# A change to a kernel

A Trainium2 kernel in raw Bass for eight cores. Each change is traced through the code before it is run; then its result is given, and at the end why.

## The inputs

From the reference program:

~~~python
kernel_name = 'mk_prb_d1_jaxref_2048_b23f8f'
def setup_inputs(seed: int = 0):
    np.random.seed(seed)
    _w = jnp.asarray
    def _L0_attn_setup():
        import jax, jax.numpy as jnp
        import numpy as np
        B, T, HID = (2, 2048, 2048)
        H, KV, D = (32, 8, 64)
        G = H // KV
        WINDOW = 256
        THETA = 10000.0
        def _rotate_half(u):
            u1, u2 = (u[..., :D // 2], u[..., D // 2:])
            return jnp.concatenate([-u2, u1], axis=-1)
        key = jax.random.key(seed)
        ks = jax.random.split(key, 10)
        s_in = 1.0 / np.sqrt(HID)
        s_o = 1.0 / np.sqrt(H * D)
        return {'x': jax.random.normal(ks[0], (B, T, HID), jnp.float32), 'Wq': jax.random.normal(ks[1], (HID, H * D), jnp.float32) * s_in, 'bq': jax.random.normal(ks[2], (H * D,), jnp.float32) * 0.01, 'Wk': jax.random.normal(ks[3], (HID, KV * D), jnp.float32) * s_in, 'bk': jax.random.normal(ks[4], (KV * D,), jnp.float32) * 0.01, 'Wv': jax.random.normal(ks[5], (HID, KV * D), jnp.float32) * s_in, 'bv': jax.random.normal(ks[6], (KV * D,), jnp.float32) * 0.01, 'Wo': jax.random.normal(ks[7], (H * D, HID), jnp.float32) * s_o, 'bo': jax.random.normal(ks[8], (HID,), jnp.float32) * 0.01, 'sinks': jax.random.normal(ks[9], (H,), jnp.float32) * 0.1}
    _L0_attn_in = _L0_attn_setup()
    def _L0_ffn_setup():
        import jax, jax.numpy as jnp
        import numpy as np
        EPS = 1e-05
        def _quant_weight(w):
            scale = jnp.mean(jnp.abs(w)) + EPS
            wq = jnp.clip(jnp.round(w / scale), -1.0, 1.0)
            return (wq, scale)
        def _quant_act(x):
            s = jnp.max(jnp.abs(x), axis=-1, keepdims=True) / 127.0 + EPS
            xq = jnp.clip(jnp.round(x / s), -128.0, 127.0)
            return (xq, s)
        def _qlinear(x, w):
            wq, ws = _quant_weight(w)
            xq, xs = _quant_act(x)
            y = jnp.einsum('bsi,oi->bso', xq, wq)
            return y * xs * ws
        key = jax.random.key(seed)
        k1, k2, k3, k4 = jax.random.split(key, 4)
        H, I = (2048, 8192)
        x = jax.random.normal(k1, (4, 4096, H), dtype=jnp.float32)
        w_gate = jax.random.normal(k2, (I, H), dtype=jnp.float32) * (1.0 / np.sqrt(H))
        w_up = jax.random.normal(k3, (I, H), dtype=jnp.float32) * (1.0 / np.sqrt(H))
        w_down = jax.random.normal(k4, (H, I), dtype=jnp.float32) * (1.0 / np.sqrt(I))
        return {'x': x, 'w_gate': w_gate, 'w_up': w_up, 'w_down': w_down}
    _L0_ffn_in = _L0_ffn_setup()
    _d = {
        "L0_attn_x": _L0_attn_in["x"],
        "L0_attn_Wq": _L0_attn_in["Wq"],
        "L0_attn_bq": _L0_attn_in["bq"],
        "L0_attn_Wk": _L0_attn_in["Wk"],
        "L0_attn_bk": _L0_attn_in["bk"],
        "L0_attn_Wv": _L0_attn_in["Wv"],
        "L0_attn_bv": _L0_attn_in["bv"],
        "L0_attn_Wo": _L0_attn_in["Wo"],
        "L0_attn_bo": _L0_attn_in["bo"],
        "L0_attn_sinks": _L0_attn_in["sinks"],
        "L0_ffn_w_gate": _L0_ffn_in["w_gate"],
        "L0_ffn_w_up": _L0_ffn_in["w_up"],
        "L0_ffn_w_down": _L0_ffn_in["w_down"],
    }
    _x0 = _d["L0_attn_x"]
    _d["L0_attn_x"] = jax.random.normal(jax.random.fold_in(jax.random.key(seed), 1), (8, 2048, 2048), dtype=_x0.dtype)
    del _x0
    return _d
~~~

## The kernel

This version passes the check below. Parts that the changes do not touch are left out, as marked.

~~~python
import numpy as np
import ml_dtypes
import concourse.bass as bass
import concourse.mybir as mybir
from concourse.bass_utils import run_bass_kernel_spmd
from contextlib import ExitStack
F32 = mybir.dt.float32
BF16 = mybir.dt.bfloat16
F8 = mybir.dt.float8e4
AX = mybir.AxisListType.X
AF = mybir.ActivationFunctionType
OP = mybir.AluOpType
C23 = 12582912.0
NEG = -1.0e30
E = 2048; HD = 2048; KVD = 512; D = 64; H = 32; NKV = 8; GQ = 4; II = 8192
# ... lines 16 to 41 left out
def build_nc(T):
    c = Ctx()
    c.T = T
    c.TCN = T // 128
# ... lines 46 to 52 left out
    c.x_d = din("x", [T, E])
# ... lines 54 to 66 left out
    c.xnh_d = scrd("xnh_sp", [2, 128, 8192], BF16)
    c.xnl_d = scrd("xnl_sp", [2, 128, 8192], BF16)
# ... lines 69 to 74 left out
    def gsb(name, shape, dt):
        return c.ges.enter_context(nc.sbuf_tensor(name, shape, dt))
    c.sem = lambda name: c.ges.enter_context(nc.semaphore(name))
    class DQ:
        def __init__(self, name, nslots):
            self.sems = [c.sem(f"{name}{i}") for i in range(nslots)]
            self.tot = [0] * nslots
        def inc(self, inst, slot=0):
            inst.then_inc(self.sems[slot], 16)
            self.tot[slot] += 16
            return (slot, self.tot[slot])
        def wait(self, eng, mark):
            eng.wait_ge(self.sems[mark[0]], mark[1])
# ... lines 88 to 90 left out
    c.idb_t = gsb("idb_t", [128, 128], BF16)
# ... lines 92 to 98 left out
    c.phz = c.sem("phz")
# ... lines 100 to 106 left out
def _attn(c):
    nc, blk, T, TCN = c.nc, c.blk, c.T, c.TCN
    cur = [(nc.sbuf_base + 31) // 32 * 32]
    def at(name, shape, dt, nbytes, off=None):
        if off is None:
            off = cur[0]
            cur[0] += (nbytes + 31) // 32 * 32
        return nc.alloc_sbuf_tensor_at(name, shape, dt, offset=off)
    xnh = at("xnh", [128, 2 * 8192], BF16, 32768)
    xnl = at("xnl", [128, 2 * 8192], BF16, 32768)
# ... lines 117 to 129 left out
    wL = [at(f"wL{i}", [128, 2048], BF16, 4096) for i in range(2)]
    qs = [at(f"qs{i}", [128, 512], F32, 2048) for i in range(2)]
    rb = [at(f"rb{i}", [128, 512], F32, 2048) for i in range(2)]
    rt2 = at("rt2", [128, 512], F32, 2048)
# ... lines 134 to 141 stand in the diff
    xn = [at(f"xn{i}", [128, E], F32, 8192) for i in range(2)]
    xhb = [at(f"xhb{i}", [128, E], BF16, 4096) for i in range(2)]
    xlb = [at(f"xlb{i}", [128, E], BF16, 4096) for i in range(2)]
    xqb = at("xqb", [128, E], BF16, 4096)
    stx = [at(f"stx{i}", [128, E], BF16, 4096) for i in range(2)]
    sth = at("sth", [128, E], BF16, 4096, o_kv[1])
    stl = at("stl", [128, E], BF16, 4096, o_kv[1] + 4096)
# ... lines 149 to 160 left out
    pln = [es1.enter_context(nc.psum_tensor(f"pln{i}", [128, 1024], BF16))
# ... lines 162 to 166 left out
    pP = psm("pP", [128, 1024])
    pf = [psm("pfq0", [128, 512]), psm("pfq1", [128, 512])]
    qC = c.DQ("qC", 1); qX = c.DQ("qX", 3); qW = c.DQ("qW", 2)
    qXs = c.DQ("qXs", 2); qNs = c.DQ("qNs", 2); qXr = c.DQ("qXr", 2)
# ... lines 171 to 178 stand in the diff
    s_hi = c.sem("s_hi"); v_fin = c.sem("v_fin"); p_car = c.sem("p_car")
    t_s = c.sem("t_s"); v_mx = c.sem("v_mx"); s_ex = c.sem("s_ex")
    v_rc = c.sem("v_rc"); p_nm = c.sem("p_nm"); t_t = c.sem("t_t")
    s_ph = c.sem("s_ph"); v_pl = c.sem("v_pl"); t_av = c.sem("t_av")
    s_oh = c.sem("s_oh"); v_ol = c.sem("v_ol")
    v_z1 = c.sem("v_z1"); s_z1 = c.sem("s_z1")
    mk = {}
# ... lines 186 to 211 left out
    NPRE = len(jobs)
# ... lines 213 to 256 left out
    for j, (h, kind, i, ch) in enumerate(jobs):
# ... lines 258 to 260 left out
    widx = {w: n for n, w in enumerate(wblk)}
# ... lines 262 to 268 left out
    def unit(U):
        h, r = U // 128, U % 128
        b, tl = r // 8, r % 8
        t = 8 * h + tl
# ... lines 273 to 287 stand in the diff
                if i >= 2:
                    eng.wait_ge(v_wl, i - 1)
                mk["w", i] = qW.inc(eng.dma_start(
                    out=wst[i % 2][:],
                    in_=c.wqkv_d[w_src(n), :, hf * 1024:(hf + 1) * 1024]), i % 2)
        def load_trig(h, ch):
            qT.inc(eng.dma_start(out=cosT[:, ch * 512:(ch + 1) * 512],
                                 in_=c.cos_d[:, (2 * h + ch) * 512:
                                             (2 * h + ch + 1) * 512]), ch)
# ... lines 297 to 329 stand in the diff
        def load_z(n):
            if n >= 2:
                m = n - 2
# ... lines 333 to 336 left out
            src = (c.wg_d, c.wu_d)[n // 64][(n % 64) // 2, :,
                                            (n % 2) * 2048:(n % 2 + 1) * 2048]
            mk["z", n] = qZ.inc(eng.dma_start(out=wsb[n % 2][:], in_=src), n % 2)
        load_w(6)
        for G in range(0, NG):
            for n in wsplit.get(G - 1, []):
                if n + 1 < NW:
                    load_w(n + 1)
            for j in jend.get(G - 1, []):
                h, kind, i, ch = jobs[j]
# ... lines 347 to 351 left out
            for j in jend.get(G - 3, []):
                h, kind, i, ch = jobs[j]
# ... lines 354 to 357 left out
            if U is not None and U % 4 == 3:
                h, b, tl, t, nk = unit(U)
# ... lines 360 to 368 left out
            if U is not None and U >= 128:
# ... lines 370 to 372 left out
                elif U - 128 + 1 < 128:
                    load_z(U - 128 + 1)
    @blk.vector
    def _(eng):
        nown = [0]
        def done(ins):
            nown[0] += 1
            ins.then_inc(v_own, 1)
        def own():
            eng.wait_ge(v_own, nown[0])
        eng.memset(c.eps_t[:], 1e-5)
        qC.wait(eng, mk["consts"])
# ... lines 385 to 405 stand in the diff
                              op1=OP.mult).then_inc(v_xn, 1)
            eng.wait_ge(v_xn, t + 1)
            done(eng.tensor_reduce(out=mv[:, 4:5], in_=xn[t % 2][:], axis=AX, op=OP.max,
                                   apply_absolute_value=True))
            own()
            done(eng.tensor_scalar(out=c.xs_all[:, t:t + 1], in0=mv[:, 4:5],
                                   scalar1=1.0 / 127.0, scalar2=1e-5, op0=OP.mult,
# ... lines 413 to 435 stand in the diff
                sc = 0.125 if wblk[n][1] == "Q" else 1.0
                sl = slice(hf * 1024, (hf + 1) * 1024)
                eng.wait_ge(s_wh, i + 1)
                eng.scalar_tensor_tensor(out=wL[n % 2][:, sl], in0=wst[i % 2][:],
                                         scalar=sc, in1=wH[n % 2][:, sl], op0=OP.mult,
                                         op1=OP.subtract, reverse1=False).then_inc(v_wl, 1)
        def rot(j):
            h, kind, i, ch = jobs[j]
            if kind == "V":
                eng.wait_ge(t_job, j + 1)
                if j >= 2:
                    eng.wait_ge(s_hi, j - 1)
                    eng.wait_ge(v_fin, j - 1)
                bsl = bvB[:, i * 128:(i + 1) * 128].unsqueeze(1).broadcast_to([128, 4, 128])
                eng.tensor_tensor(out=rb[j % 2][:].rearrange("p (t x) -> p t x", t=4),
                                  in0=pf[j % 2][:].rearrange("p (t x) -> p t x", t=4),
                                  in1=bsl, op=OP.add).then_inc(v_r, 1)
                eng.wait_ge(v_r, j + 1)
                eng.memset(smt[0][:, 7:8], 0.0).then_inc(v_jf, 1)
                return
            k = qk_idx[j]
            eng.wait_ge(t_rt, k + 1)
            qT.wait(eng, mk["trig", h, ch])
            if j >= 1:
                eng.wait_ge(v_r, j)
            eng.tensor_tensor(out=rt2[:], in0=pf[j % 2][:],
                              in1=sinT[:, ch * 512:(ch + 1) * 512],
                              op=OP.mult).then_inc(v_jf, 1)
            eng.wait_ge(v_jf, j + 1)
            eng.wait_ge(p_cos, k + 1)
            eng.tensor_tensor(out=rb[j % 2][:], in0=rb[j % 2][:], in1=rt2[:],
                              op=OP.add).then_inc(v_r, 1)
        def job_out(j):
            h, kind, i, ch = jobs[j]
            if kind == "Q":
                hi, lo = qH[i % 2], qL[i % 2]
            elif kind == "K":
                hi, lo = kH[i % 2], kL[i % 2]
            else:
                hi, lo = vH[i % 2], vL[i % 2]
            sl = slice(ch * 512, (ch + 1) * 512)
            eng.wait_ge(s_hi, j + 1)
# ... lines 478 to 502 stand in the diff
            eng.wait_ge(s_ph, U + 1)
            eng.tensor_tensor(
                out=ptL[U % 2][:].rearrange("p (h x) -> p h x", h=2)[:, :, c0:384],
# ... lines 506 to 508 left out
        def row_max(U):
            h, b, tl, t, nk = unit(U)
# ... lines 511 to 513 left out
            if tl < 2:
# ... lines 515 to 534 left out
        for G in range(-1, NG):
            pu, ns = prev_u(G), next_s(G)
# ... lines 537 to 545 left out
            for j in jend.get(G - 2, []):
                job_out(j)
            for n in wsplit.get(G, []):
                w_lo(n)
            if ns is not None and G in G_PRE:
                row_max(ns)
                recips(ns)
            U = unit_of(G)
            if U is not None and U >= 128 and U % 2 == 1:
                n = U - 128
                qZ.wait(eng, mk["z", n])
                eng.tensor_reduce(out=c.wsum[:, n:n + 1], in_=wsb[n % 2][:], axis=AX,
                                  op=OP.add, apply_absolute_value=True).then_inc(v_z1, 1)
        for k in range(2):
            qO.wait(eng, mk["o", NU // 4 - 2 + k])
        eng.memset(c.dum[:, 1:2], 0.0).then_inc(c.phz, 1)
    @blk.scalar
    def _(eng):
# ... lines 564 to 603 stand in the diff
            for hf in range(2):
                i = 2 * n + hf
                sc = 0.125 if wblk[n][1] == "Q" else 1.0
                qW.wait(eng, mk["w", i])
                eng.activation(out=wH[n % 2][:, hf * 1024:(hf + 1) * 1024],
                               in_=wst[i % 2][:], func=AF.Copy, bias=0.0,
                               scale=sc).then_inc(s_wh, 1)
        def q_in(j):
            h, kind, i, ch = jobs[j]
            if kind == "V":
                return
            k = qk_idx[j]
            bias = c.bq_t[:, i:i + 1] if kind == "Q" else c.bk_t[:, i:i + 1]
            eng.wait_ge(t_job, j + 1)
            if j >= 2 and j - 2 in qk_idx:
                eng.wait_ge(t_rt, qk_idx[j - 2] + 1)
                eng.wait_ge(p_cos, qk_idx[j - 2] + 1)
            eng.activation(out=qs[j % 2][:], in_=pf[j % 2][:], func=AF.Identity,
                           bias=bias, scale=1.0).then_inc(s_qs, 1)
        def job_hi(j):
            h, kind, i, ch = jobs[j]
            sl = slice(ch * 512, (ch + 1) * 512)
            eng.wait_ge(v_r, j + 1)
            if kind == "Q":
                hi = qH[i % 2]
                n = 128 * h + 8 * (i - 1)
                if n > 0:
                    eng.wait_ge(t_s, n)
            else:
                hi = (kH if kind == "K" else vH)[i % 2]
                if h == 0 and i == 1:
                    for r in range(2):
                        qNs.wait(eng, mk["ns", TCN - 1, r])
                n = 128 * h + 32 * (i - 1)
                if n > 0:
                    eng.wait_ge(t_s if kind == "K" else t_av, n)
                if h == 1 or i >= 2:
                    eng.wait_ge(p_car, min(i - 1, 4) if h == 0 else 4)
# ... lines 642 to 669 stand in the diff
            eng.wait_ge(t_t, U + 1)
            if U >= 2:
                eng.wait_ge(t_av, U - 1)
            eng.activation(
                out=ptH[U % 2][:].rearrange("p (h x) -> p h x", h=2)[:, :, c0:384],
                in_=pP[:].rearrange("p (h x) -> p h x", h=2)[:, :, c0:384],
                func=AF.Copy, bias=0.0, scale=1.0).then_inc(s_ph, 1)
        def exps(U):
            h, b, tl, t, nk = unit(U)
# ... lines 679 to 682 left out
            for hd in range(2):
                eng.activation(out=pb[U % 2][:, hd * 392 + c0:hd * 392 + 385],
                               in_=pS[U % 2][:, hd * 512 + c0:hd * 512 + 385],
                               func=AF.Exp, bias=smt[U % 2][:, hd:hd + 1], scale=1.0,
                               accum_out=smt[U % 2][:, 2 + hd:3 + hd]).then_inc(s_ex, 1)
        def o_hi(U):
            k = (U // 4) % 2
            eng.wait_ge(t_av, U + 1)
            if U >= 8 and U % 4 == 0:
                qO.wait(eng, mk["o", U // 4 - 2])
            eng.activation(out=oH[k][:, (U % 4) * 128:(U % 4 + 1) * 128],
                           in_=pP[:, 0:128],
                           func=AF.Copy, bias=0.0, scale=1.0).then_inc(s_oh, 1)
        for G in range(-1, NG):
            pu, ns = prev_u(G), next_s(G)
# ... lines 698 to 705 left out
            for j in jend.get(G - 1, []):
                job_hi(j)
            for n in wsplit.get(G, []):
                w_hi(n)
            if ns is not None and G in G_PRE:
                exps(ns)
            U = unit_of(G)
            if U is not None and U >= 128 and U % 2 == 0:
                n = U - 128
                qZ.wait(eng, mk["z", n])
                eng.activation(out=wsb[n % 2][:], in_=wsb[n % 2][:], func=AF.Abs,
                               bias=0.0, scale=1.0,
                               accum_out=c.wsum[:, n:n + 1]).then_inc(s_z1, 1)
        eng.activation(out=c.dum[:, 0:1], in_=c.eps_t[:], func=AF.Copy, bias=0.0,
                       scale=0.0).then_inc(c.phz, 1)
    @blk.gpsimd
    def _(eng):
# ... lines 723 to 729 stand in the diff
            if j not in qk_idx:
                return
            h, kind, i, ch = jobs[j]
            eng.wait_ge(s_qs, qk_idx[j] + 1)
            if j >= 2:
                eng.wait_ge(s_hi, j - 1)
                eng.wait_ge(v_fin, j - 1)
            qT.wait(eng, mk["trig", h, ch])
            eng.tensor_tensor(out=rb[j % 2][:], in0=qs[j % 2][:],
                              in1=cosT[:, ch * 512:(ch + 1) * 512],
                              op=OP.mult).then_inc(p_cos, 1)
        def carry(j):
            h, kind, i, ch = jobs[j]
            if h != 0 or ch != 1 or kind == "Q":
# ... lines 744 to 749 left out
            for dst, src in pr:
                ins = eng.tensor_copy(out=dst[:, i * 256:(i + 1) * 256],
                                      in_=src[i % 2][:, 768:1024])
            if kind == "V":
                ins.then_inc(p_car, 1)
# ... lines 755 to 766 stand in the diff
            for hd in range(2):
                sl = slice(hd * 392 + c0, hd * 392 + 384)
                eng.wait_ge(v_rc, 2 * U + hd + 1)
                eng.tensor_scalar(out=pb[U % 2][:, sl], in0=pb[U % 2][:, sl],
                                  scalar1=smt[U % 2][:, 4 + hd:5 + hd], scalar2=None,
                                  op0=OP.mult).then_inc(p_nm, 1)
        for G in range(-1, NG):
            ns = next_s(G)
            if ns is not None and G not in G_PRE:
                norm(ns)
            for j in jend.get(G, []):
                cos_part(j)
            if ns is not None and G in G_PRE:
                norm(ns)
            if G == 0:
                for j in range(NPRE):
                    carry(j)
            for j in jend.get(G - 3, []):
                carry(j)
        eng.memset(c.dum[:, 2:3], 0.0).then_inc(c.phz, 1)
# ... lines 787 to 812 stand in the diff
                j = pend.pop(0)[0]
                eng.wait_ge(s_qs, qk_idx[j] + 1)
                eng.matmul(pf[j % 2][:], c.RT_t[:], qs[j % 2][:], start=True,
                           stop=True).then_inc(t_rt, 1)
        def job_begin(j):
            h, kind, i, ch = jobs[j]
            n = widx[h, kind, i]
            if ch == 0:
                eng.wait_ge(s_wh, 2 * n + 2)
                eng.wait_ge(v_wl, 2 * n + 2)
# ... lines 823 to 830 stand in the diff
            h, kind, i, ch = jobs[j]
            wi = widx[h, kind, i] % 2
            if kind == "V":
                tl, r = k // 48, k % 48
                kt, ps = r // 3, r % 3
                w = (wL if ps == 1 else wH)[wi][:, kt * 128:(kt + 1) * 128]
                o = ch * 8192 + kt * 512 + tl * 128
                x = (xnl if ps == 2 else xnh)[:, o:o + 128]
                return eng.matmul(pf[j % 2][:, tl * 128:(tl + 1) * 128], x, w,
# ... lines 840 to 842 left out
            o = ch * 8192 + kt * 512
            x = (xnl if ps == 1 else xnh)[:, o:o + 512]
            return eng.matmul(pf[j % 2][:], w, x, start=(k == 0), stop=(k == 47))
        state = [0, 0]
        def fill(ticks, stop_at):
            while ticks > 0 and state[0] < stop_at:
# ... lines 849 to 854 left out
                for k in range(state[1], state[1] + n):
                    ins = job_mm(j, k)
                ticks -= n * per
                state[1] += n
                if state[1] == tot:
                    ins.then_inc(t_job, 1)
# ... lines 861 to 865 left out
            rope()
            for p in pend:
                p[1] -= 1
# ... lines 869 to 887 stand in the diff
            c0 = (3 - nk) * 128
            need = jpos[h, "Q", b, tl // 4]
# ... lines 890 to 897 stand in the diff
                eng.wait_ge(s_ex, 2 * (U - 2) + 2)
            for ps in range(3):
                for hd in range(2):
                    rows = slice(hd * 64, hd * 64 + 64)
                    q = (qL if ps == 2 else qH)[b % 2][rows, tl * 128:(tl + 1) * 128]
# ... lines 903 to 905 left out
                    st = ps == 0
                    if h == 1 and tl < 2:
                        w = 256 - tl * 128
                        eng.matmul(pS[U % 2][:, o:o + w], q,
                                   kc[rows, g * 256 + tl * 128:(g + 1) * 256],
                                   start=st, stop=False)
# ... lines 912 to 917 left out
            for hd in range(2):
# ... lines 919 to 922 left out
                ins = eng.matmul(pS[U % 2][:, o + 256:o + 384], c.idb_t[:],
                                 mask2[:, 128:256], start=False, stop=True)
            ins.then_inc(t_s, 1)
        def transp(U):
            h, b, tl, t, nk = unit(U)
            for hd in (1, 0):
# ... lines 929 to 931 left out
                for kc in range(3 - nk, 3):
                    ins = eng.transpose(
# ... lines 934 to 936 left out
            ins.then_inc(t_t, 1)
        def avs(U):
            h, b, tl, t, nk = unit(U)
            g = b // 4
            eng.wait_ge(v_fin, jpos[h, "V", g, tl // 4] + 1)
            eng.wait_ge(v_pl, U + 1)
            for kc in range(3 - nk, 3):
                for ps in range(3):
                    for hd in range(2):
# ... lines 946 to 953 left out
                        ins = eng.matmul(
# ... lines 955 to 958 left out
            ins.then_inc(t_av, 1)
        scores(0)
        for G in range(0, NG):
            pu, ns, U = prev_u(G), next_s(G), unit_of(G)
# ... lines 963 to 988 left out
def _wo(c):
    nc, blk, T, TCN = c.nc, c.blk, c.T, c.TCN
# ... lines 991 to 1005 left out
    s_wo = c.sem("s_wo"); v_wo = c.sem("v_wo"); t_y = c.sem("t_y")
    t_bo = c.sem("t_bo"); v_bo = c.sem("v_bo"); v_y0 = c.sem("v_y0"); v_ty = c.sem("v_ty")
    s_d = c.sem("s_d"); v_d = c.sem("v_d")
    mk = {}
    @blk.sync
    def _(eng):
# ... lines 1012 to 1042 left out
        eng.wait_ge(v_ty, TCN)
# ... lines 1044 to 1060 left out
    def _(eng):
        eng.wait_ge(c.phz, PB)
        q_b.wait(eng, mk["bo"])
        for eb in range(4):
            ins = eng.matmul(p15[1][:, eb * 512:(eb + 1) * 512], c.on1_t[:],
                             xb15[0:1, eb * 512:(eb + 1) * 512], start=True, stop=True)
        ins.then_inc(t_bo, 1)
        for t in range(TCN):
            pp = p15[t % 2]
            q_o.wait(eng, mk["o", t])
# ... lines 1071 to 1074 left out
            for hdc in range(16):
# ... lines 1076 to 1079 left out
                for eb in range(4):
# ... lines 1081 to 1085 left out
                    ins = eng.matmul(a, ll, wh, start=False, stop=(hdc == 15))
            ins.then_inc(t_y, 1)
        eng.wait_ge(v_y0, TCN)
        eng.transpose(p15[0][:, 0:128], c.idf_t[:], c.idf_t[:]).then_inc(c.phz, 1)
    @blk.vector
    def _(eng):
        eng.wait_ge(c.phz, PB)
        eng.wait_ge(t_bo, 1)
        eng.tensor_copy(out=bo_b[:], in_=p15[1][:]).then_inc(v_bo, 1)
# ... lines 1095 to 1099 left out
        for t in range(TCN):
            for n in (4 * t + 1, 4 * t + 3):
                q_d.wait(eng, mk["d", n])
# ... lines 1103 to 1106 left out
            if t >= 2:
                q_y.wait(eng, mk["y", t - 2])
            eng.tensor_tensor(out=ty[t % 2][:], in0=p15[t % 2][:], in1=bo_b[:],
                              op=OP.add).then_inc(v_y0, 1)
            q_x.wait(eng, mk["x", t])
            eng.wait_ge(v_y0, t + 1)
            eng.tensor_tensor(out=ty[t % 2][:], in0=ty[t % 2][:], in1=xb15[:],
                              op=OP.add).then_inc(v_ty, 1)
        q_y.wait(eng, mk["y", TCN - 2])
        q_y.wait(eng, mk["y", TCN - 1])
        eng.memset(c.dum[:, 1:2], 0.0).then_inc(c.phz, 1)
    @blk.scalar
    def _(eng):
        eng.wait_ge(c.phz, PB)
        for i in range(16):
            q_w.wait(eng, mk["w", i])
            eng.activation(out=woh_s[:, i * 2048:(i + 1) * 2048], in_=stg[i % 2][:],
                           func=AF.Copy, bias=0.0, scale=1.0).then_inc(s_wo, 1)
        for n in range(0, 64, 2):
            q_d.wait(eng, mk["d", n])
            eng.activation(out=stg[n % 2][:], in_=stg[n % 2][:], func=AF.Abs, bias=0.0,
                           scale=1.0,
                           accum_out=c.wsum[:, 128 + n:129 + n]).then_inc(s_d, 1)
        eng.activation(out=c.dum[:, 0:1], in_=c.eps_t[:], func=AF.Copy, bias=0.0,
                       scale=0.0).then_inc(c.phz, 1)
    es.close()
def _ffn(c):
    nc, blk, T, TCN, SCN = c.nc, c.blk, c.T, c.TCN, c.SCN
# ... lines 1135 to 1142 left out
    def at(name, shape, dt, nbytes, off=None):
        if off is None:
            off = cur[0]
            cur[0] += (nbytes + 31) // 32 * 32
        return nc.alloc_sbuf_tensor_at(name, shape, dt, offset=off)
# ... lines 1148 to 1182 left out
    v_sc = c.sem("v_sc"); t_sc = c.sem("t_sc")
    v_ts = c.sem("v_ts"); s_sg = c.sem("s_sg"); v_zq = c.sem("v_zq")
    t_u = c.sem("t_u"); v_g = c.sem("v_g"); s_si = c.sem("s_si")
    v_z = c.sem("v_z"); v_m = c.sem("v_m"); s_ab = c.sem("s_ab")
    t_rm = c.sem("t_rm"); v_rm = c.sem("v_rm"); v_bc = c.sem("v_bc")
    t_bc = c.sem("t_bc"); v_xb = c.sem("v_xb")
    t_k = c.sem("t_k"); t_zf = c.sem("t_zf"); v_y = c.sem("v_y")
    v_sm = c.sem("v_sm"); v_zt = c.sem("v_zt")
    mk = {}
# ... lines 1192 to 1196 left out
    def grp(k):
# ... lines 1198 to 1247 left out
    def _(eng):
        eng.wait_ge(c.phz, PB)
        def load(tile):
# ... lines 1251 to 1257 left out
            if tile[0] == "w":
                _, g, j = tile
                src = (c.wg_d, c.wu_d)[j % 2][g, :, (j // 2) * 1024:(j // 2 + 1) * 1024]
            elif tile[0] == "d":
                cb, kt = tile[1] // 32, 2 * (tile[1] % 32)
                src = c.wd_d[cb, :, kt * 512:(kt + 2) * 512]
            else:
                _, t, p = tile
                if t % 4 == 0 and p == 0:
                    for i in range(4):
                        q_zs.wait(eng, mk[("z", UL + t + i)])
                src = c.zt_d[t, :, p * 1024:(p + 1) * 1024]
# ... lines 1270 to 1294 left out
        for k in range(NK):
# ... lines 1296 to 1298 left out
            else:
                q_zs.wait(eng, mk[("z", NU - 4 + k)])
# ... lines 1301 to 1317 left out
        q_yo.wait(eng, mk[("o", NK - 2)])
        q_yo.wait(eng, mk[("o", NK - 1)])
    @blk.vector
    def _(eng):
        eng.wait_ge(c.phz, PB)
        nsm = [0]
        def done(ins):
            nsm[0] += 1
            ins.then_inc(v_sm, 1)
# ... lines 1327 to 1331 left out
        done(eng.tensor_reduce(out=smf[:, 0:3],
                               in_=c.wsum[:].rearrange("p (m x) -> p m x", m=3),
                               axis=AX, op=OP.add))
        self_wait()
        eng.tensor_copy(out=smf[:, 12:13], in_=smf[:, 0:1]).then_inc(v_sc, 1)
        eng.wait_ge(t_sc, 1)
        done(eng.tensor_scalar(out=smf[:, 3:6], in0=pT[:, 0:3],
                               scalar1=float(2.0 ** -24), scalar2=1e-5,
                               op0=OP.mult, op1=OP.add))
        self_wait()
        done(eng.reciprocal(out=smf[:, 6:9], in_=smf[:, 3:6]))
        done(eng.tensor_scalar(out=xsu[:], in0=c.xs_all[:], scalar1=smf[:, 4:5],
                               scalar2=None, op0=OP.mult))
        self_wait()
        done(eng.reciprocal(out=epsz[:], in_=xsu[:]))
        done(eng.tensor_scalar(out=xssw[:], in0=xsu[:], scalar1=smf[:, 5:6],
                               scalar2=None, op0=OP.mult))
        self_wait()
        done(eng.tensor_scalar(out=epsz[:], in0=epsz[:], scalar1=1e-5, scalar2=None,
                               op0=OP.mult))
        self_wait()
        eng.tensor_copy(out=smf[:, 13:14], in_=epsz[:, 0:1]).then_inc(v_sc, 1)
        def quant(tile):
            n = pos[tile]
            col = 8 if tile[0] == "d" else 6 + tile[2] % 2
            q_it.wait(eng, mk[tile])
            eng.tensor_scalar(out=ring[n % 4][:], in0=ring[n % 4][:],
                              scalar1=smf[:, col:col + 1], scalar2=C23,
                              op0=OP.mult, op1=OP.add).then_inc(v_ts, 1)
        def zquant(tile):
            n = pos[tile]
            _, t, p = tile
            q_it.wait(eng, mk[tile])
            sl = mB[:, t * 128:(t + 1) * 128].unsqueeze(1).broadcast_to([128, 8, 128])
            r3 = ring[n % 4][:].rearrange("p (k x) -> p k x", k=8)
            eng.tensor_tensor(out=r3, in0=r3, in1=sl, op=OP.mult).then_inc(v_zt, 1)
# ... lines 1368 to 1374 left out
            eng.tensor_scalar(out=zqT[t % 2][:, p * 1024:(p + 1) * 1024],
                              in0=ring[n % 4][:], scalar1=C23, scalar2=C23,
                              op0=OP.add, op1=OP.subtract).then_inc(v_zq, 1)
        for j in range(8):
            quant(("w", 0, j))
        def bcast(col4, i):
            if i >= 1:
                eng.wait_ge(t_bc, i)
            for j in range(4):
                ins = eng.tensor_scalar(out=bc[:, j * 128:(j + 1) * 128], in0=ones[:],
                                        scalar1=col4[:, j:j + 1], scalar2=None,
                                        op0=OP.mult)
                if j == 3:
                    ins.then_inc(v_bc, 1)
        def bcast_out(dst, i):
            eng.wait_ge(t_bc, i + 1)
            eng.tensor_copy(out=dst, in_=pB[:]).then_inc(v_xb, 1)
# ... lines 1392 to 1395 left out
        def gate(u):
            g, s, b = unit(u)
            eng.wait_ge(t_u, u + 1)
            if u >= 4:
                eng.wait_ge(v_m, u - 3)
                q_zs.wait(eng, mk[("z", u - 4)])
            eng.tensor_tensor(out=za[u % 4][:], in0=pu6[2 * (u % 3)][:],
                              in1=xsB[:, s * 512:(s + 1) * 512],
                              op=OP.mult).then_inc(v_g, 1)
        def zmul(u):
            eng.wait_ge(s_si, u + 1)
            eng.tensor_tensor(out=za[u % 4][:], in0=za[u % 4][:],
                              in1=pu6[2 * (u % 3) + 1][:],
                              op=OP.mult).then_inc(v_z, 1)
# ... lines 1410 to 1417 left out
        def row_scale(s):
# ... lines 1419 to 1424 left out
            ins = eng.scalar_tensor_tensor(out=s2c[:, cs], in0=smf[:, 9:13],
# ... lines 1426 to 1483 left out
    def _(eng):
        eng.wait_ge(c.phz, PB)
        eng.wait_ge(v_sc, 2)
        def sign(tile):
            n = pos[tile]
            eng.wait_ge(v_ts, nsg[tile])
            if tile[0] == "w":
                _, g, j = tile
                o = ((g % 2) * 2 + j % 2) * 4096 + (j // 2) * 1024
                dst = w8[:, o:o + 1024]
                if g >= 2 and j == 0:
                    eng.wait_ge(t_u, min(8 * (g - 1), UL))
            else:
                i = tile[1]
                if i < 64:
                    dst = wdA[:, i * 1024:(i + 1) * 1024]
                else:
                    if i % 16 == 0:
                        eng.wait_ge(t_u, UL + 4 * ((i - 64) // 16 + 1))
                    dst = wdB[:, (i - 64) * 1024:(i - 63) * 1024]
            eng.activation(out=dst, in_=ring[n % 4][:], func=AF.Sign, bias=nC23[:],
                           scale=1.0, saturate=False).then_inc(s_sg, 1)
        def zabs(u):
            eng.wait_ge(v_z, u + 1)
            eng.activation(out=pu6[2 * (u % 3)][:], in_=za[u % 4][:], func=AF.Abs,
                           bias=0.0, scale=1.0).then_inc(s_ab, 1)
        for j in range(8):
            sign(("w", 0, j))
        for u in range(NU):
# ... lines 1513 to 1516 left out
            eng.activation(out=za[u % 4][:], in_=za[u % 4][:], func=AF.Silu, bias=0.0,
                           scale=smf[:, 3:4]).then_inc(s_si, 1)
# ... lines 1519 to 1653 left out
    xs = np.ascontiguousarray(np.asarray(L0_attn_x, np.float32))
# ... lines 1655 to 1660 left out
def kernel(**inputs):
    T = 2048
# ... lines 1663 to 1666 left out
~~~

## The check

Each version is built for the chip and then run in the instruction-level simulator with its race detector on. The run must end, and the outputs must be finite and agree with the reference within bounds. A version can fail by a data race, a semaphore race, a deadlock, NaN or inf, wrong values, a read of memory that it has not written, or a refusal by the build. The simulator fills memory that was never written with NaN and refuses most reads of bytes that still belong to an earlier tile.

## Change 1, to the kernel above

~~~diff
--- before.py
+++ after.py
@@ -134,8 +134,8 @@
     bvB = at("bvB", [128, 512], F32, 2048)
     snk = at("snk", [128, H], F32, 128)
     mask2 = at("mask2", [128, 256], BF16, 512)
-    lst = [at(f"lst{i}", [128, 24], F32, 96) for i in range(2)]
-    lmv = [at(f"lmv{i}", [128, 8], F32, 32) for i in range(2)]
+    lst = [at(f"lst{i}", [128, 24], F32, 96) for i in range(4)]
+    lmv = [at(f"lmv{i}", [128, 8], F32, 32) for i in range(4)]
     smt = [at(f"smt{i}", [128, 8], F32, 32) for i in range(2)]
     o_L = cur[0]
     xb = [at(f"xb{i}", [128, E], F32, 8192) for i in range(3)]
@@ -171,8 +171,9 @@
     qT = c.DQ("qT", 2); qO = c.DQ("qOs", 2); qZ = c.DQ("qZ", 2)
     v_bn = c.sem("v_bn"); s_std = c.sem("s_std"); v_xn = c.sem("v_xn")
     s_xh = c.sem("s_xh"); p_xl = c.sem("p_xl"); v_xq = c.sem("v_xq")
-    s_xq = c.sem("s_xq"); t_ln = c.sem("t_ln"); s_le = c.sem("s_le")
-    v_le = c.sem("v_le"); v_own = c.sem("v_own"); v_cst = c.sem("v_cst")
+    s_xq = c.sem("s_xq"); t_lh = c.sem("t_lh"); t_ll = c.sem("t_ll")
+    t_lq = c.sem("t_lq"); s_lh = c.sem("s_lh"); s_lq = c.sem("s_lq")
+    s_ll = c.sem("s_ll"); v_ll = c.sem("v_ll"); v_own = c.sem("v_own"); v_cst = c.sem("v_cst")
     s_wh = c.sem("s_wh"); v_wl = c.sem("v_wl")
     t_job = c.sem("t_job"); s_qs = c.sem("s_qs"); t_rt = c.sem("t_rt")
     p_cos = c.sem("p_cos"); v_jf = c.sem("v_jf"); v_r = c.sem("v_r")
@@ -273,15 +274,17 @@
         return h, b, tl, t, min(t, 2) + 1
     @blk.sync
     def _(eng):
+        def load_x(t):
+            if t >= 3:
+                eng.wait_ge(v_xn, t - 2)
+            mk["x", t] = qX.inc(eng.dma_start(
+                out=xb[t % 3][:], in_=c.x_d[t * 128:(t + 1) * 128, :]), t % 3)
+        for t in range(2):
+            load_x(t)
         for dst, src in [(c.idb_t, c.idb_d), (c.idf_t, c.idf_d), (c.RT_t, c.RT_d),
                          (c.on1_t, c.on1_d), (c.bq_t, c.bq_d), (c.bk_t, c.bk_d),
                          (snk, c.sinks_d), (bvB, c.bv_d), (mask2, c.mask_d)]:
             mk["consts"] = qC.inc(eng.dma_start(out=dst[:], in_=src), 0)
-        def load_x(t):
-            if t >= 3:
-                eng.wait_ge(s_xq, t - 2)
-            mk["x", t] = qX.inc(eng.dma_start(
-                out=xb[t % 3][:], in_=c.x_d[t * 128:(t + 1) * 128, :]), t % 3)
         def load_w(n):
             for hf in range(2):
                 i = 2 * n + hf
@@ -297,33 +300,39 @@
             mk["trig", h, ch] = qT.inc(eng.dma_start(
                 out=sinT[:, ch * 512:(ch + 1) * 512],
                 in_=c.sin_d[:, (2 * h + ch) * 512:(2 * h + ch + 1) * 512]), ch)
-        def store_ln(t):
-            eng.wait_ge(s_le, 4 * (t + 1))
+        def store_xq(t):
+            eng.wait_ge(s_lq, 2 * (t + 1))
             s, tl = t // 4, t % 4
             mk["xs", t] = qXs.inc(eng.dma_start(
                 out=c.xq_d[s].rearrange("p (e x) -> p e x", e=16)[
                     :, :, tl * 128:(tl + 1) * 128],
                 in_=stx[t % 2][:].rearrange("p (e x) -> p e x", e=16)), t % 2)
-            if t >= 8:
-                eng.wait_ge(v_le, 2 * (t + 1))
-                for i, (d, st) in enumerate([(c.xnh_d, sth), (c.xnl_d, stl)]):
-                    mk["ns", t, i] = qNs.inc(eng.dma_start(
-                        out=d[s - 2].rearrange("p (e x) -> p e x", e=16)[
-                            :, :, tl * 128:(tl + 1) * 128],
-                        in_=st[:].rearrange("p (e x) -> p e x", e=16)), i)
-        for t in range(2):
-            load_x(t)
+        def store_n(t, i):
+            s, tl = t // 4, t % 4
+            if i == 0:
+                eng.wait_ge(s_lh, 2 * (t + 1))
+            else:
+                eng.wait_ge(s_ll, t + 1)
+                eng.wait_ge(v_ll, t + 1)
+            mk["ns", t, i] = qNs.inc(eng.dma_start(
+                out=(c.xnh_d, c.xnl_d)[i][s - 2].rearrange("p (e x) -> p e x", e=16)[
+                    :, :, tl * 128:(tl + 1) * 128],
+                in_=(sth, stl)[i][:].rearrange("p (e x) -> p e x", e=16)), i)
+        load_x(2)
         load_w(0)
-        load_x(2)
         for ch in range(2):
             load_trig(0, ch)
-        for t in range(17):
-            if t in (0, 1, 8, 10, 12):
-                load_w({0: 1, 1: 2, 8: 3, 10: 4, 12: 5}[t])
+        for t in range(TCN + 1):
             if t + 3 < TCN:
                 load_x(t + 3)
+            if 8 <= t < TCN:
+                store_n(t, 0)
             if t >= 1:
-                store_ln(t - 1)
+                store_xq(t - 1)
+            if t >= 9:
+                store_n(t - 1, 1)
+            if t in (2, 5, 10, 12, 14):
+                load_w({2: 1, 5: 2, 10: 3, 12: 4, 14: 5}[t])
         for s in range(2):
             qXs.wait(eng, mk["xs", TCN - 2 + s])
             qNs.wait(eng, mk["ns", TCN - 1, s])
@@ -385,21 +394,20 @@
         eng.tensor_scalar(out=c.bq_t[:], in0=c.bq_t[:], scalar1=0.125, scalar2=None,
                           op0=OP.mult).then_inc(v_cst, 1)
         def bn(t):
-            st = lst[t % 2]
+            st = lst[t % 4]
             qX.wait(eng, mk["x", t])
             for i in range(4):
                 ins = eng.bn_stats(out=st[:, i * 6:(i + 1) * 6],
                                    in_=xb[t % 3][:, i * 512:(i + 1) * 512])
             done(ins)
             own()
-            eng.bn_aggr(out=lmv[t % 2][:, 0:2], in_=st[:]).then_inc(v_bn, 1)
+            eng.bn_aggr(out=lmv[t % 4][:, 0:2], in_=st[:]).then_inc(v_bn, 1)
         def ln(t):
-            mv = lmv[t % 2]
+            mv = lmv[t % 4]
             eng.wait_ge(s_std, t + 1)
             done(eng.reciprocal(out=mv[:, 3:4], in_=mv[:, 2:3]))
             if t >= 2:
-                eng.wait_ge(p_xl, t - 1)
-                eng.wait_ge(s_xh, t - 1)
+                eng.wait_ge(s_xq, t - 1)
             own()
             eng.tensor_scalar(out=xn[t % 2][:], in0=xb[t % 3][:], scalar1=mv[:, 0:1],
                               scalar2=mv[:, 3:4], op0=OP.subtract,
@@ -413,23 +421,25 @@
                                    op1=OP.add))
             own()
             done(eng.reciprocal(out=mv[:, 5:6], in_=c.xs_all[:, t:t + 1]))
+        def ln_q(t):
+            eng.wait_ge(p_xl, t + 1)
+            eng.wait_ge(s_xh, t + 1)
             own()
-            eng.tensor_scalar(out=xb[t % 3][:], in0=xn[t % 2][:], scalar1=mv[:, 5:6],
-                              scalar2=C23, op0=OP.mult, op1=OP.add).then_inc(v_xq, 1)
+            eng.tensor_scalar(out=xn[t % 2][:], in0=xn[t % 2][:],
+                              scalar1=lmv[t % 4][:, 5:6], scalar2=C23, op0=OP.mult,
+                              op1=OP.add).then_inc(v_xq, 1)
         def ln_out(t):
             s, tl = t // 4, t % 4
             if t >= 9:
                 qNs.wait(eng, mk["ns", t - 1, 1])
-            for i in range(2):
-                eng.wait_ge(t_ln, 6 * t + 3 + i)
-                if t < 8:
-                    dst = xnl[:, s * 8192:(s + 1) * 8192].rearrange(
-                        "p (e x) -> p e x", e=16)[:, 8 * i:8 * i + 8,
-                                                  tl * 128:(tl + 1) * 128]
-                else:
-                    dst = stl[:].rearrange("p (e x) -> p e x", e=16)[:, 8 * i:8 * i + 8, :]
-                eng.tensor_copy(out=dst, in_=pln[2 + i][:].rearrange(
-                    "p (e x) -> p e x", e=8)).then_inc(v_le, 1)
+            eng.wait_ge(t_ll, 2 * t + 1)
+            if t < 8:
+                dst = xnl[:, s * 8192:(s + 1) * 8192].rearrange(
+                    "p (e x) -> p e x", e=16)[:, 0:8, tl * 128:(tl + 1) * 128]
+            else:
+                dst = stl[:].rearrange("p (e x) -> p e x", e=16)[:, 0:8, :]
+            eng.tensor_copy(out=dst, in_=pln[2][:].rearrange(
+                "p (e x) -> p e x", e=8)).then_inc(v_ll, 1)
         def w_lo(n):
             for hf in range(2):
                 i = 2 * n + hf
@@ -478,25 +488,26 @@
             eng.tensor_tensor(out=lo[:, sl], in0=rb[j % 2][:], in1=hi[:, sl],
                               op=OP.subtract).then_inc(v_fin, 1)
         bn(0)
-        for t in range(TCN + 1):
-            if t + 1 < TCN:
-                bn(t + 1)
+        bn(1)
+        for t in range(TCN + 3):
             if t < TCN:
                 ln(t)
-            if t >= 1:
+            if 1 <= t <= TCN:
                 ln_out(t - 1)
-            if t in (0, 1, 8, 9, 11, 13):
-                w_lo({0: 0, 1: 1, 8: 2, 9: 3, 11: 4, 13: 5}[t])
-            if t == 5:
-                rot(0)
-            if t == 6:
-                job_out(0)
-            if t == 8:
-                rot(1)
-            if t >= 9 and t - 7 < NPRE:
-                rot(t - 7)
-            if t >= 9 and t - 8 < NPRE:
-                job_out(t - 8)
+            if t in (2, 4, 10, 12, 14, 16):
+                w_lo({2: 0, 4: 1, 10: 2, 12: 3, 14: 4, 16: 5}[t])
+            if t in (6, 8):
+                rot(t // 2 - 3)
+            if t >= 10 and t - 8 < NPRE:
+                rot(t - 8)
+            if t in (8, 10):
+                job_out(t // 2 - 4)
+            if t >= 12 and t - 10 < NPRE:
+                job_out(t - 10)
+            if t + 2 < TCN:
+                bn(t + 2)
+            if t < TCN:
+                ln_q(t)
         def p_lo(U):
             h, b, tl, t, nk = unit(U)
             c0 = (3 - nk) * 128
@@ -564,40 +575,56 @@
         eng.wait_ge(v_cst, 1)
         def std(t):
             eng.wait_ge(v_bn, t + 1)
-            eng.activation(out=lmv[t % 2][:, 2:3], in_=lmv[t % 2][:, 1:2], func=AF.Sqrt,
+            eng.activation(out=lmv[t % 4][:, 2:3], in_=lmv[t % 4][:, 1:2], func=AF.Sqrt,
                            bias=c.eps_t[:], scale=1.0).then_inc(s_std, 1)
         def x_hi(t):
             eng.wait_ge(v_xn, t + 1)
             if t >= 2:
-                eng.wait_ge(t_ln, 6 * (t - 2) + 2)
+                eng.wait_ge(t_lh, 2 * (t - 1))
                 eng.wait_ge(p_xl, t - 1)
             eng.activation(out=xhb[t % 2][:], in_=xn[t % 2][:], func=AF.Copy, bias=0.0,
                            scale=1.0).then_inc(s_xh, 1)
         def x_q(t):
             eng.wait_ge(v_xq, t + 1)
             if t >= 1:
-                eng.wait_ge(t_ln, 6 * t)
-            eng.activation(out=xqb[:], in_=xb[t % 3][:], func=AF.Copy, bias=-C23,
+                eng.wait_ge(t_lq, 2 * t)
+            eng.activation(out=xqb[:], in_=xn[t % 2][:], func=AF.Copy, bias=-C23,
                            scale=1.0).then_inc(s_xq, 1)
-        def ln_out(t):
+        def half_of(ap, e0):
+            return ap.rearrange("p (e x) -> p e x", e=16)[:, e0:e0 + 8, :]
+        def ln_hi(t):
             s, tl = t // 4, t % 4
-            for i, grp in enumerate((0, 1, 4, 5)):
-                eng.wait_ge(t_ln, 6 * t + grp + 1)
-                e0 = 8 * (i % 2)
-                if i >= 2:
-                    if i == 2 and t >= 2:
-                        qXs.wait(eng, mk["xs", t - 2])
-                    dst = stx[t % 2][:].rearrange("p (e x) -> p e x", e=16)[:, e0:e0 + 8, :]
-                elif t < 8:
-                    dst = xnh[:, s * 8192:(s + 1) * 8192].rearrange(
-                        "p (e x) -> p e x", e=16)[:, e0:e0 + 8, tl * 128:(tl + 1) * 128]
+            for i in range(2):
+                eng.wait_ge(t_lh, 2 * t + i + 1)
+                if t < 8:
+                    dst = half_of(xnh[:, s * 8192:(s + 1) * 8192], 8 * i)[
+                        :, :, tl * 128:(tl + 1) * 128]
                 else:
                     if i == 0 and t >= 9:
                         qNs.wait(eng, mk["ns", t - 1, 0])
-                    dst = sth[:].rearrange("p (e x) -> p e x", e=16)[:, e0:e0 + 8, :]
-                eng.activation(out=dst, in_=pln[grp][:].rearrange(
-                    "p (e x) -> p e x", e=8), func=AF.Copy, bias=0.0,
-                    scale=1.0).then_inc(s_le, 1)
+                    dst = half_of(sth[:], 8 * i)
+                eng.activation(out=dst, in_=pln[i][:].rearrange("p (e x) -> p e x", e=8),
+                               func=AF.Copy, bias=0.0, scale=1.0).then_inc(s_lh, 1)
+        def ln_lo(t):
+            s, tl = t // 4, t % 4
+            eng.wait_ge(t_ll, 2 * t + 2)
+            if t < 8:
+                dst = half_of(xnl[:, s * 8192:(s + 1) * 8192], 8)[
+                    :, :, tl * 128:(tl + 1) * 128]
+            else:
+                if t >= 9:
+                    qNs.wait(eng, mk["ns", t - 1, 1])
+                dst = half_of(stl[:], 8)
+            eng.activation(out=dst, in_=pln[3][:].rearrange("p (e x) -> p e x", e=8),
+                           func=AF.Copy, bias=0.0, scale=1.0).then_inc(s_ll, 1)
+        def ln_xq(t):
+            for i in range(2):
+                eng.wait_ge(t_lq, 2 * t + i + 1)
+                if i == 0 and t >= 2:
+                    qXs.wait(eng, mk["xs", t - 2])
+                eng.activation(out=half_of(stx[t % 2][:], 8 * i),
+                               in_=pln[4 + i][:].rearrange("p (e x) -> p e x", e=8),
+                               func=AF.Copy, bias=0.0, scale=1.0).then_inc(s_lq, 1)
         def w_hi(n):
             if n >= 2:
                 eng.wait_ge(t_job, wlast[wblk[n - 2]] + 1)
@@ -642,28 +669,29 @@
             eng.activation(out=hi[:, sl], in_=rb[j % 2][:], func=AF.Copy, bias=0.0,
                            scale=1.0).then_inc(s_hi, 1)
         std(0)
-        for t in range(TCN + 1):
-            if t + 1 < TCN:
-                std(t + 1)
+        std(1)
+        for t in range(TCN + 2):
             if t < TCN:
                 x_hi(t)
-            if t >= 1:
-                ln_out(t - 1)
+            if 1 <= t <= TCN:
+                x_q(t - 1)
+                ln_lo(t - 1)
+            if t + 2 < TCN:
+                std(t + 2)
             if t < TCN:
-                x_q(t)
-            if t in (0, 1, 8, 9, 11, 13):
-                w_hi({0: 0, 1: 1, 8: 2, 9: 3, 11: 4, 13: 5}[t])
-            if t == 4:
-                q_in(0)
-            if t == 5:
-                q_in(1)
-                job_hi(0)
-            if t == 8:
-                job_hi(1)
-            if t >= 8 and t - 6 < NPRE:
-                q_in(t - 6)
+                ln_hi(t)
+            if 1 <= t <= TCN:
+                ln_xq(t - 1)
+            if t in (1, 3, 9, 11, 13, 15):
+                w_hi({1: 0, 3: 1, 9: 2, 11: 3, 13: 4, 15: 5}[t])
+            if t in (7, 9):
+                job_hi((t - 7) // 2)
+            if t >= 11 and t - 9 < NPRE:
+                job_hi(t - 9)
+            if t in (5, 6):
+                q_in(t - 5)
             if t >= 9 and t - 7 < NPRE:
-                job_hi(t - 7)
+                q_in(t - 7)
         def p_hi(U):
             h, b, tl, t, nk = unit(U)
             c0 = (3 - nk) * 128
@@ -723,7 +751,7 @@
         def x_lo(t):
             eng.wait_ge(s_xh, t + 1)
             if t >= 2:
-                eng.wait_ge(t_ln, 6 * (t - 2) + 4)
+                eng.wait_ge(t_ll, 2 * (t - 1))
             eng.tensor_tensor(out=xlb[t % 2][:], in0=xn[t % 2][:], in1=xhb[t % 2][:],
                               op=OP.subtract).then_inc(p_xl, 1)
         def cos_part(j):
@@ -755,12 +783,10 @@
         for t in range(TCN + 1):
             if t < TCN:
                 x_lo(t)
-            if t == 4:
-                cos_part(0)
-            if t == 5:
-                cos_part(1)
-            if t >= 8 and t - 6 < NPRE:
-                cos_part(t - 6)
+            if t in (5, 6):
+                cos_part(t - 5)
+            if t >= 9 and t - 7 < NPRE:
+                cos_part(t - 7)
         def norm(U):
             h, b, tl, t, nk = unit(U)
             c0 = (3 - nk) * 128
@@ -787,26 +813,30 @@
     @blk.tensor
     def _(eng):
         qC.wait(eng, mk["consts"])
+        def ln_tr(t, i, src, sem):
+            for g in range(2):
+                for k in range(8):
+                    col = g * 1024 + k * 128
+                    ins = eng.transpose(pln[2 * i + g][:, k * 128:(k + 1) * 128],
+                                        src[:, col:col + 128], c.idb_t[:])
+                ins.then_inc(sem, 1)
         def ln_t(t):
-            for grp in range(6):
-                src = (xhb[t % 2], xlb[t % 2], xqb)[grp // 2]
-                if grp == 0:
-                    eng.wait_ge(s_xh, t + 1)
-                elif grp == 2:
-                    eng.wait_ge(p_xl, t + 1)
-                elif grp == 4:
-                    eng.wait_ge(s_xq, t + 1)
+            if t < TCN:
+                eng.wait_ge(s_xh, t + 1)
                 if t >= 1:
-                    if grp in (2, 3):
-                        eng.wait_ge(v_le, 2 * (t - 1) + grp - 1)
-                    else:
-                        eng.wait_ge(s_le, 4 * (t - 1) + (grp + 1 if grp < 2 else grp - 1))
-                for k in range(8):
-                    col = (grp % 2) * 1024 + k * 128
-                    ins = eng.transpose(pln[grp][:, k * 128:(k + 1) * 128],
-                                        src[:, col:col + 128], c.idb_t[:])
-                    if k == 7:
-                        ins.then_inc(t_ln, 1)
+                    eng.wait_ge(s_lh, 2 * t)
+                ln_tr(t, 0, xhb[t % 2], t_lh)
+            if t >= 1:
+                eng.wait_ge(s_xq, t)
+                if t >= 2:
+                    eng.wait_ge(s_lq, 2 * (t - 1))
+                ln_tr(t - 1, 2, xqb, t_lq)
+            if t < TCN:
+                eng.wait_ge(p_xl, t + 1)
+                if t >= 1:
+                    eng.wait_ge(v_ll, t)
+                    eng.wait_ge(s_ll, t)
+                ln_tr(t, 1, xlb[t % 2], t_ll)
         pend = []
         def rope(force=False):
             while pend and (force or pend[0][1] <= 0):
@@ -823,8 +853,9 @@
             if j >= 2:
                 eng.wait_ge(v_jf, j - 1)
             if h == 0 and j < 4:
-                eng.wait_ge(s_le, 16 * (ch + 1) - 2)
-                eng.wait_ge(v_le, 8 * (ch + 1))
+                eng.wait_ge(s_lh, 8 * (ch + 1))
+                eng.wait_ge(s_ll, 4 * (ch + 1))
+                eng.wait_ge(v_ll, 4 * (ch + 1))
             if h == 1 and kind == "K":
                 qXr.wait(eng, mk["xr", ch])
         def job_mm(j, k):
@@ -869,19 +900,21 @@
         def whole(j):
             for _ in range(4):
                 fill(48, j + 1)
-        for t in range(4):
+        for t in range(5):
             ln_t(t)
         whole(0)
-        ln_t(4)
+        ln_t(5)
         whole(1)
-        for t in (5, 6, 7):
+        for t in (6, 7):
             ln_t(t)
+        rope(True)
+        ln_t(8)
         for j in range(2, 8):
             whole(j)
-            ln_t(j + 6)
+            ln_t(j + 7)
+        ln_t(15)
         rope(True)
-        ln_t(14)
-        ln_t(15)
+        ln_t(16)
         def scores(U):
             h, b, tl, t, nk = unit(U)
             g = b // 4
@@ -890,8 +923,10 @@
             need = max(need, jpos[h, "K", g, tl // 4])
             eng.wait_ge(v_fin, need + 1)
             if U == 0:
-                eng.wait_ge(s_le, 4 * TCN)
-                eng.wait_ge(v_le, 2 * TCN)
+                eng.wait_ge(s_lh, 2 * TCN)
+                eng.wait_ge(s_lq, 2 * TCN)
+                eng.wait_ge(s_ll, TCN)
+                eng.wait_ge(v_ll, TCN)
             if h == 1 and tl == 0 and b % 4 == 0:
                 eng.wait_ge(p_car, 4)
             if U >= 2:
~~~

### Trace

1. Hunks in diff order.
   - `lst` and `lmv` go from 2 to 4 buffers.
   - Semaphores `t_ln/s_le/v_le` split into `t_lh/t_ll/t_lq`, `s_lh/s_lq/s_ll`, `v_ll`.
   - Sync: `load_x` moves ahead of the constants and waits on `v_xn`. `store_ln` becomes `store_xq` and `store_n`, and the `load_w` trips become 2, 5, 10, 12, 14.
   - Vector: `lmv[t % 4]`. `ln` waits `s_xq`. The new `ln_q` quantizes in place into `xn`. `ln_out` keeps only `pln[2]`. The loop runs to TCN+3 with `rot` and `job_out` on new trips.
   - Scalar: `ln_hi`, `ln_lo`, `ln_xq`, and new trips for `w_hi`, `job_hi`, `q_in`.
   - GpSimd: `x_lo` waits `t_ll`, and `cos_part` moves to new trips.
   - Tensor: `ln_t(t)` transposes hi(t), xq(t-1), lo(t). `job_begin` waits change, the whole/ln order changes, and `scores(0)` waits on four semaphores.

2. Is `xb[t % 3]` reloaded too early? `load_x(t)` waits `v_xn >= t-2`, which is the completion of `ln(t-3)`, and `ln_q` no longer touches `xb`. The `bn_stats` reads were retired by `own()`. For t=3 the wait is 1, meaning `ln(0)` finished. The slot is free.

3. `xn[t % 2]` now has four readers: `x_hi`, `x_lo`, `tensor_reduce` and `x_q`, and `ln_q` overwrites it. `ln_q(t)` waits `p_xl >= t+1`, `s_xh >= t+1` and `own()`. `ln(t)` then waits `s_xq >= t-1`, so `x_q(t-2)` has read it. At t=2 the value is 1, from `x_q(0)`. All four readers are ordered.

4. `lmv` at depth 4: `bn(t+2)` rewrites columns 0:2 of set (t-2)%4. Their last uses were `std(t-2)` (waited via `s_std`) and `ln(t-2)` (waited via `v_xn`). Column 5 is rewritten by `ln(t+4)`, after `s_xq >= t+3`, so `ln_q(t)` is long finished. The `own()` in `ln_q` also covers the column 5 reciprocal; the Trainium skill's VectorE page says that the automatic DRAIN does not make a same-engine read-after-write safe.

5. PSUM banks `pln[0..5]`, each 1024 bf16 = 2048 bytes, one bank apiece.
   - hi(t) waits `s_lh >= 2t`, both halves of t-1.
   - xq(t-1) waits `s_lq >= 2(t-1)`, both halves of t-2.
   - lo(t) waits `v_ll >= t` and `s_ll >= t`.
   - At t=1 the values are 2, 0 (skipped) and 1, 1. At t=16 only xq(15) runs, with `s_xq >= 16` and `s_lq >= 30`.
   - Readers wait per group: `t_lh 2t+i+1`, `t_ll 2t+1` for vector, `2t+2` for scalar.
   - No collision: each reader follows its own group and each writer follows both readers.

6. Staging `sth`/`stl`: `ln_hi(t)` waits `ns(t-1,0)`. `ln_out` and `ln_lo` wait `ns(t-1,1)`. `store_n(t,1)` waits both `s_ll` and `v_ll` at t+1. `stx[t % 2]` waits `xs(t-2)`. At t=9, `store_n(8,0)` sits in sync trip 8, ahead of anything needing scalar trip 9. These close.

7. Liveness without the jobs, trip t. Vector `ln(t)` needs `x_q(t-2)`, in scalar trip t-1. Scalar `x_q(t-1)` needs `ln_q(t-1)`, at the end of vector trip t-1. `ln_q(t)` needs `x_lo(t)`, which needs lo(t-2). `std(t+2)` needs `bn(t+2)` in vector trip t, and its load is in sync trip t-1. No cycle here.

8. Weights: `load_w(1)` at sync trip 2 needs `w_lo(0)` at vector trip 2, which needs `w_hi(0)` at scalar trip 1. `load_w(2)` at 5 needs `w_lo(1)` at 4. `load_w(3)` at 10 needs `w_lo(2)` at 10, fed by `w_hi(2)` at 9. These move forward.

9. The first jobs.
   - Job 0: `q_in(0)` at scalar 5, `cos_part(0)` at gpsimd 5, `rot(0)` at vector 6, `job_hi(0)` at 7, `job_out(0)` at 8.
   - Job 1: `q_in` 6, `cos_part` 6, `rot(1)` 8, `job_hi(1)` 9, `job_out(1)` 10.
   - Job 1's rope, if it has one, is forced by `rope(True)` after `ln_t(7)`, before `ln_t(8)`, so vector trip 8 can go on.

10. Reuse of `rb[j % 2]`. `cos_part(j)` has `eng.wait_ge(s_hi, j - 1)` and `eng.wait_ge(v_fin, j - 1)`, and the V branch of `rot(j)` has the same pair. `v_fin` gets one increment per `job_out`. So `rot(j)` can finish only after `job_out(j-2)`, whichever kind j is: a V job waits directly, another waits `p_cos >= k+1`, which comes from `cos_part(j)`. Does the new vector order respect this?
   - j=2: `rot(2)` at t=10 needs `v_fin >= 1`; `job_out(0)` ran at t=8.
   - j=3: `rot(3)` at t=11 needs `v_fin >= 2`; `job_out(1)` ran at t=10.
   - j=4: `rot(t - 8)` gives `rot(4)` at t=12 and needs `v_fin >= 3`, from `job_out(2)`. `if t >= 12 and t - 10 < NPRE: job_out(t - 10)` puts `job_out(2)` at t=12 also, printed after `rot`.

11. Hence at t=12 the vector queue stands at `rot(4)`, with `job_out(2)` behind it. `v_fin` is 2. GpSimd, if job 4 is Q or K, stands in `cos_part(4)` (trip 11) at `v_fin >= 3`. Neither can move. The old loop used `rot(t - 7)` and `job_out(t - 8)`: `rot(4)` at 11 and `job_out(2)` at 10, one trip earlier, so it was safe.

12. Could the trip be skipped because NPRE is at most 4? The assignment of `jobs` is left out. However, `whole(6)` on the tensor queue waits `v_jf >= 5`, the increment of `rot(4)`, and `ln_t(13)` follows it. Thus `rot(4)` must lie in this vector loop for the original to run at all, so NPRE exceeds 4. A second source of `v_fin` is not printed; `job_out` is its only printed producer.

13. Downstream: vector never issues `bn(14)`, scalar stalls at `std(14)`, and GpSimd gets no further in its LN loop. The remaining change in `scores(0)` waits for all four evacuation counts (32, 32, 16, 16), which match the totals, but it is never reached.

14. Weighing: the buffer, bank and staging accesses are ordered. The `rot(4)` before `job_out(2)` inversion is a cycle on every schedule, since the vector engine's waits hold its own program order. No race or wrong value is met before it. The forecast is a hang around LN trip 12.

Verdict before the run: it deadlocks (chance of passing: 4 in 100).

### Result

The version deadlocked.

~~~text
DeadlockException: Deadlock detected!
simulate(): machine quiescent with 5 timeline(s) still parked — deadlock:
  Core 0: DVE waits for an instruction of its own.
  Core 0: DVE is stuck at I-1314 (EventSemaphore, just before kernel.py:460): v_fin (Sem144) is 2 and must be >= 3. DVE I-1319 (TensorTensor, kernel.py:488) would add 1, but comes 5 instructions after this wait, on the same engine; 93 more instructions would add to it.
  Core 0: PE is stuck at I-11658 (EventSemaphore, just before kernel.py:876): v_jf (Sem141) is 4 and must be >= 5. DVE I-1317 (Memset, kernel.py:464) would add 1, but comes 3 instructions after I-1314, where DVE is stuck; 91 more instructions would add to it.
  Core 0: PL is stuck at I-8916 (EventSemaphore, just before kernel.py:755): s_xh (Sem122) is 13 and must be >= 14. ACT I-5496 (Activation, kernel.py:585) would add 1, but comes 17 instructions after I-5479, where ACT is stuck; 2 more instructions would add to it.
  Core 0: SP is stuck at I-211 (EventSemaphore, just before kernel.py:317): s_lh (Sem129) is 24 and must be >= 26. ACT I-5483 (Activation, kernel.py:606) would add 1, but comes 4 instructions after I-5479, where ACT is stuck; 7 more instructions would add to it.
  Core 0: ACT is stuck at I-5479 (EventSemaphore, just before kernel.py:578): v_bn (Sem119) is 14 and must be >= 15. DVE I-1326 (BNStatsAggregate, kernel.py:404) would add 1, but comes 12 instructions after I-1314, where DVE is stuck; 1 more instruction would add to it.
~~~

## Trying a fix

Steps 10 and 11 found this. DVE I-1314 is the V branch wait of `rot(4)`, `v_fin` 2 against 3, and I-1319 is `job_out(2)` behind it. The repair must issue `job_out(j - 2)` before `rot(j)`; swapping the blocks keeps every trip number and also covers j = 5 to 7.

~~~diff
--- before.py
+++ after.py
@@ -497,12 +497,12 @@
             if t in (2, 4, 10, 12, 14, 16):
                 w_lo({2: 0, 4: 1, 10: 2, 12: 3, 14: 4, 16: 5}[t])
+            if t in (8, 10):
+                job_out(t // 2 - 4)
+            if t >= 12 and t - 10 < NPRE:
+                job_out(t - 10)
             if t in (6, 8):
                 rot(t // 2 - 3)
             if t >= 10 and t - 8 < NPRE:
                 rot(t - 8)
-            if t in (8, 10):
-                job_out(t // 2 - 4)
-            if t >= 12 and t - 10 < NPRE:
-                job_out(t - 10)
             if t + 2 < TCN:
                 bn(t + 2)
~~~

`job_out(2)` needs `job_hi(2)`, in scalar trip 11, which the stuck scalar queue has passed; it lifts `v_fin` to 3 before `rot(4)`. Later pairs follow likewise, and `job_out(5)` frees `cos_part(7)` ahead of `rot(7)`. At trips 8 and 10 the moved `job_out` needs only scalar trips 7 and 9. The risk is a left-out wait or the late rope of job 6 or 7, or a race beyond the old hang. A pass is likely. Chance of passing: 87 in 100.

The patched version passed the check.

The run confirms that, with `job_out(2)` above `rot(4)`, all eight cores finish with outputs in bounds; the patched version was not run on a chip. The patch cures the fault. It gives up a little freedom in trips 8 and 10, where `rot(1)` and `rot(2)` now stand behind `job_out(0)` and `job_out(1)`, which they do not need. That `job_out(5)` frees `cos_part(7)` rests on job 7's kind, which is left out.

## Why change 1 failed

In one engine's queue, a wait may not stand ahead of the only increment that can meet it. `rot(j)` needs `v_fin >= j - 1`, so `job_out(j - 2)` has to be issued first. Before the change, from job 3 on, `rot(j)` stood in trip j + 7 and the `job_out(j - 2)` that it needed in trip j + 6.

A chip would hang too: the Trainium skill's page on hangs lists an unsatisfiable set of semaphore waits as a cause.

The trace in hindsight. The forecast was right. Steps 10 and 11 decided it.

Step 11's "if job 4 is Q or K" is settled: job 4 is V, so Pool passed `cos_part(4)` and stopped later, in `x_lo(13)`. Step 13's "vector never issues `bn(14)`, scalar stalls at `std(14)`" holds.

Steps 9 and 12 rested partly on left-out lines (kinds of jobs, NPRE); the result confirms that `rot(4)` is in this loop. The failing version stopped in vector trip 12, so it did not run the data ordering of steps 2 to 6 in full. The patched version keeps those lines and passed.

Step 13's "GpSimd gets no further in its LN loop" carries over step 11's condition unstated and is false as written: Pool ran on past `cos_part(4)` into trip 13.

To carry over. When software-pipelined stages are moved to other trips, tabulate for each engine the trip and printed position of every wait and of the increment it needs, through every job until the trip formulas of both the wait and its producer have become regular, counting order within one trip as program order. Here jobs 2 and 3, the first to reuse a two-deep buffer, still pass, and job 4 is the first that fails.
